# A change to a kernel

A Trainium2 kernel in raw Bass. Each change is traced through the code before it is run; then its result is given, and at the end why.

## The inputs

From the reference program:

~~~python
kernel_name = 'mk_decoder_postln_d2_seqx_r8_01f5c1'
~~~

The reference program's inputs, by name, type and shape:

~~~text
x: float32 [32, 128, 128]
ctx_1024: float32 [32, 128, 128]
L0_attn_Wq: float32 [24, 128]
L0_attn_Wk: float32 [24, 128]
L0_attn_Wv: float32 [128, 128]
L0_attn_Wo: float32 [128, 128]
L0_attn_scale: float32 []
L0_xattn_ln_gamma: float32 [128]
L0_xattn_ln_beta: float32 [128]
L0_xattn_w_q: float32 [128, 1024]
L0_xattn_w_kv: float32 [128, 2048]
L0_xattn_w_out: float32 [1024, 128]
L0_xattn_b_out: float32 [128]
L0_xattn_gate: float32 [1]
L0_ffn_router_w: float32 [128, 8]
L0_ffn_gate_proj: float32 [8, 128, 352]
L0_ffn_up_proj: float32 [8, 128, 352]
L0_ffn_down_proj: float32 [8, 352, 128]
L1_attn_W_in: float32 [400, 128]
L1_attn_conv_w: float32 [384, 4]
L1_attn_conv_b: float32 [384]
L1_attn_A_param: float32 [16]
L1_attn_dt_bias: float32 [16]
L1_attn_W_out: float32 [128, 128]
L1_xattn_Wq_c: float32 [128, 128]
L1_xattn_bq_c: float32 [128]
L1_xattn_Wk_s: float32 [128, 128]
L1_xattn_bk_s: float32 [128]
L1_xattn_Wv_s: float32 [128, 128]
L1_xattn_bv_s: float32 [128]
L1_xattn_Wq_s: float32 [128, 128]
L1_xattn_bq_s: float32 [128]
L1_xattn_Wk_c: float32 [128, 128]
L1_xattn_bk_c: float32 [128]
L1_xattn_Wv_c: float32 [128, 128]
L1_xattn_bv_c: float32 [128]
L1_xattn_Wg: float32 [128, 256]
L1_xattn_bg: float32 [128]
L1_ffn_Wr: float32 [128, 8]
L1_ffn_br: float32 [8]
L1_ffn_W1: float32 [8, 128, 512]
L1_ffn_b1: float32 [8, 512]
L1_ffn_W2: float32 [8, 512, 128]
L1_ffn_b2: float32 [8, 128]
~~~

## The kernel

This version passes the check below. Parts that the changes do not touch are left out, as marked.

~~~python
from contextlib import ExitStack
import numpy as np
import concourse.bass as bass
from concourse import mybir
F32 = mybir.dt.float32
F32R = mybir.dt.float32r
BF16 = mybir.dt.bfloat16
I32 = mybir.dt.int32
U32 = mybir.dt.uint32
ALU = mybir.AluOpType
ACT = mybir.ActivationFunctionType
AX = mybir.AxisListType
NB = 32
HB = 16
NT = 39
EPS = 1e-5
NEG = -1e38
WE = 1152
# ... lines 19 to 25 left out
C_E, C_DD, C_MQ, C_MK, C_N0 = 0, 256, 512, 513, 514
C_ID, C_MASK, C_N1 = 514, 642, 770
C_TRI, C_ONE, C_MASKS = 770, 898, 1026
C_SEL = 1154
C_HM = C_SEL + 1024
# ... lines 31 to 34 left out
C_N = C_J + 40
# ... lines 36 to 68 left out
    def add(self, eng, fn, wait, inc, step=1):
        waits = []
        for t in wait:
            if t is not None and self.seen.get((eng, t[0]), 0) < t[1]:
                self.seen[(eng, t[0])] = t[1]
                waits.append(t)
        if inc is not None:
            inc = (inc.split(".")[0] if step == 1 else inc) + "." + eng
        if inc is not None and inc not in self.sems:
            self.sems[inc] = self.ctx.enter_context(self.nc.semaphore(inc.replace(".", "_")))
            self.count[inc] = 0
        self.q[eng].append((waits, fn, inc, step))
        if inc is None:
            return None
        self.count[inc] += step
        return (inc, self.count[inc])
    def play(self, eng, e):
        for waits, fn, inc, step in self.q[eng]:
# ... lines 87 to 91 left out
def build(nc, a, out, stop="F"):
    with ExitStack() as ctx:
        P = Prog(nc, ctx)
        def mm(o, lhsT, rhs, start=True, stop=True, wait=(), inc=None):
            return P.add("pe", lambda e: e.matmul(o, lhsT, rhs, start=start, stop=stop,
                                                  skip_group_check=True), wait, inc)
        def tp(o, i, wait=(), inc=None):
            return P.add("pe", lambda e: e.transpose(o, i, ident), wait, inc)
        def tt(o, x, y, op, wait=(), inc=None, eng="dve"):
            return P.add(eng, lambda e: e.tensor_tensor(o, x, y, op), wait, inc)
# ... lines 102 to 105 left out
        def stt(o, x, s, y, op0, op1, wait=(), inc=None):
            return P.add("dve", lambda e: e.scalar_tensor_tensor(out=o, in0=x, scalar=s, in1=y, op0=op0, op1=op1),
                         wait, inc)
        def red(o, x, op, wait=(), inc=None, neg=False):
            return P.add("dve", lambda e: e.tensor_reduce(o, x, AX.X, op, negate=neg), wait, inc)
        def scan(o, x, y, wait=(), inc=None):
            return P.add("dve", lambda e: e.tensor_tensor_scan(o, x, y, 0.0, ALU.mult, ALU.add), wait, inc)
        def cp(o, x, wait=(), inc=None, eng="dve"):
            if eng == "act":
                return P.add("act", lambda e: e.activation(o, x, ACT.Copy), wait, inc)
            return P.add(eng, lambda e: e.tensor_copy(o, x), wait, inc)
        def rcp(o, x, wait=(), inc=None):
            return P.add("dve", lambda e: e.reciprocal(o, x), wait, inc)
        def act(o, x, f, wait=(), inc=None, bias=0.0, scale=1.0, accum=None):
            if accum is None:
                return P.add("act", lambda e: e.activation(o, x, f, bias=bias, scale=scale), wait, inc)
            return P.add("act", lambda e: e.activation(o, x, f, bias=bias, scale=scale, accum_out=accum), wait, inc)
        def fill(o, v, wait=(), inc=None, eng="dve"):
            return P.add(eng, lambda e: e.memset(o, v), wait, inc)
        def dma(o, x, wait=(), inc=None, eng="sp"):
            return P.add(eng, lambda e: e.dma_start(o, x), wait, inc, 16)
        top = [nc.sbuf_base + (-nc.sbuf_base) % 64]
        def at(name, cols, dt=F32, off=None):
            size = cols * (2 if dt == BF16 else 4)
            size += -size % 64
            if off is None:
                off = top[0]
                top[0] += size
            return nc.alloc_sbuf_tensor_at(name, [128, cols], dt, offset=off)
# ... lines 135 to 139 left out
        r0 = top[0]
        XT = at("XT", NB * 128)[:, :]
        CT = at("CT", NB * 128)[:, :]
        KON = at("KON", C_N)[:, :]
        PAR = at("PAR", S_N + 64)[:, :]
        ident = KON[:, C_ID:C_ID + 128]
        identb = at("identb", 128, BF16)[:, :]
        maskb = at("maskb", 512, BF16)[:, :]
        masksb = at("masksb", 512, BF16)[:, :]
# ... lines 149 to 157 left out
        r2 = region(12288)
        QB = [at(f"QB{i}", 4096, off=r2 + 16384 * i)[:, :].rearrange("p (h t) -> p h t", h=16) for i in range(2)]
        VB = [at(f"VB{i}", 2048, off=r2 + 32768 + 8192 * i)[:, :].rearrange("p (b d) -> p b d", b=2) for i in range(2)]
        HI = [at(f"HI{i}", 512, F32R, off=r2 + 40960 + 2048 * i)[:, :] for i in range(2)]
        KS = [at(f"KS{i}", 512, F32R, off=r2 + 45056 + 2048 * i)[:, :] for i in range(2)]
        WFt = at("WFt", 8 * WF, off=r2)[:, :]
        r3 = region(2048 + 1024 + 1024)
        AL = at("AL", 2048, F32R, off=r3)[:, :].rearrange("p (h c) -> p h c", h=16)
# ... lines 166 to 169 left out
        WQA = at("WQA", 256, off=r4)[:, :].rearrange("p (t c) -> p t c", t=2)
        WKA = at("WKA", 256, off=r4 + 1024)[:, :].rearrange("p (t c) -> p t c", t=2)
        WVA = at("WVA", 256, off=r4 + 2048)[:, :]
        AHI = at("AHI", 2048, F32R, off=r4 + 8192)[:, :].rearrange("p (h c) -> p h c", h=16)
        WOA = at("WOA", 256, off=r4 + 3072)[:, :].rearrange("p (t c) -> p t c", t=2)
# ... lines 175 to 186 stand in the diff
        SW = at("SW", 16)[:, :]
        o_bt = top[0]
        BT = at("BT", 128)[:, :]
        BTZ = at("BTZ", 128)[:, :]
        RTE = at("RTE", 360)[:, :]
        PS = [ctx.enter_context(nc.psum_tensor(f"bank{i}", [128, 512], F32)) for i in range(8)]
        bank = [t[:, :] for t in PS]
        rel = {}
        def last(key):
            return rel.get(key, [])
        WQR = at("WQR", 128, off=r3 + 12288)[:, :]
        t_kon0 = dma(KON[0:128, 0:C_N0], a["kon"][:, 0:C_N0], inc="ld.kon0", eng="act")
# ... lines 199 to 214 left out
        t_mf = stt(MF[0:24, :], KON[0:24, C_E:C_E + 256], PAR[0:24, S_SCALE:S_SCALE + 1],
                   KON[0:24, C_DD:C_DD + 256], ALU.mult, ALU.add, wait=[t_par, t_kon0], inc="A.mf")
        t = mm(bank[7][:, 0:256], WQR[0:24, :], MF[0:24, :], wait=[t_mf, t_wqr], inc="A.wq")
        t_wq = cp(WQA, bank[7][:, 0:256].rearrange("p (t c) -> p t c", t=2), wait=[t], inc="A.wqc")
        rel["Y"] = [t_wq]
        t_mfr = t
        cp(identb, ident, wait=[t_kon1], inc="k.bf")
        for j in range(4):
            t_bf = cp(maskb[:, 128 * j:128 * j + 128], KON[:, C_MASK:C_MASK + 128], inc="k.bf")
        t_sw = fill(SW[:, 0:1], -0.5, inc="k.sw", eng="pool")
        nln = [0]
        def ln_stats(z, wait):
            k = nln[0] % 12
            nln[0] += 1
            t = P.add("dve", lambda e: e.bn_stats(ST[k][:, 0:6], z), list(wait) + last(("ln", k)), "ln.st")
            t = P.add("dve", lambda e: e.bn_aggr(MV[k][:, 0:2], ST[k][:, 0:6]), [t], "ln.ag")
            t = ts(MV[k][:, 2:3], MV[k][:, 1:2], EPS, None, ALU.add, wait=[t], inc="ln.ep")
            t = tt(MV[k][:, 3:4], MV[k][:, 2:3], SW[:, 0:1], ALU.pow, wait=[t, t_sw], inc="ln.pw", eng="pool")
            return k, t
        def ln_apply(o, z, st, wait, inc):
            k, t = st
            t = ts(o, z, MV[k][:, 0:1], MV[k][:, 3:4], ALU.subtract, ALU.mult, wait=list(wait) + [t], inc=inc)
# ... lines 237 to 265 stand in the diff
            k = ring[nM[0] % len(ring)]
            nM[0] += 1
            return k
        tA = {}
        def A_q(c, t):
            g = mm(bank[3], WQA[:, t, :], XT[:, 512 * c:512 * c + 512], wait=[t_wq, t_xt[c]] + last("P"), inc="A.q")
            tA["qh", c, t] = cp(HI[0], bank[3], wait=[g] + last(("HI", 0)), inc="A.hi", eng="act")
        def A_q2(c, t):
            g = stt(QA[c % 2][:, t, :], HI[0], KON[:, C_MQ:C_MQ + 1], bank[3], ALU.mult, ALU.add,
                    wait=[tA["qh", c, t]] + last(("QA", c % 2)), inc="A.qc")
            rel["P"] = rel[("HI", 0)] = [g]
            tA["q", c, t] = g
        def A_k(c, t):
            g = mm(bank[3], WKA[:, t, :], XT[:, 512 * c:512 * c + 512], wait=[t_wk, t_xt[c]] + last("P"), inc="A.k")
            tA["kh", c, t] = cp(HI[1], bank[3], wait=[g] + last(("HI", 1)), inc="A.hi", eng="act")
        def A_k2(c, t):
            g = stt(KS[t], HI[1], KON[:, C_MK:C_MK + 1], bank[3], ALU.mult, ALU.add,
                    wait=[tA["kh", c, t]] + last(("KS", t)), inc="A.kc")
            rel["P"] = rel[("HI", 1)] = [g]
            for j in range(4):
                r = slice(32 * j, 32 * j + 32)
                src = KS[t][r, :].rearrange("p (b s) -> p b s", b=4)
                if c == 0:
                    k = cp(KB[0][r, t, :, j, :], src, wait=[g, t_kb[0]], inc="A.kd")
                else:
                    k = dma(KB[c % 2][r, t, :, j, :].bitcast(F32), src.bitcast(F32),
                            wait=[g, t_kb[c % 2]] + last(("KB", c % 2)), inc=f"A.kd{c % 2}{t}")
            rel[("KS", t)] = [k]
            tA["k", c, t] = k
        def A_v(b):
            m = m_bank()
            g = mm(bank[m][:, 0:256], XT[:, 128 * b:128 * b + 128], WVA, wait=[t_wv, t_xt[b // 4]] + last(("M", m)),
                   inc="A.v")
            rel[("XT", b)] = [g]
            g = cp(VA[b % 4], bank[m][:, 0:256], wait=[g] + last(("VA", b % 4)), inc="A.vc", eng="act")
            rel[("M", m)] = [g]
            tA["v", b] = g
        def A_S(u):
            b, t = u // 2, u % 2
            c = b // 4
            sb = bank[u % 2]
            mm(sb, identb, maskb, start=True, stop=False,
               wait=[t_bf, tA["q", c, t], tA["k", c, t]] + last(("S", u % 2)))
# ... lines 309 to 320 left out
        def A_T(u):
            tb = bank[(2, 6)[u % 2]]
            g = sm_tp("A", u, tb, tA["n", u], last(("T", u % 2)))
            g = cp(PT[u % 3], tb.rearrange("p (j s) -> p j s", j=4), wait=[g] + last(("PT", u % 3)), inc="A.pt",
                   eng="act")
            rel[("T", u % 2)] = [g]
            tA["pt", u] = g
        def A_AV(u):
            b, t = u // 2, u % 2
            for j in range(4):
                g = mm(bank[4][32 * j:32 * j + 32, 128 * t:128 * t + 128],
                       VA[b % 4][:, 128 * t + 32 * j:128 * t + 32 * j + 32], PT[u % 3][:, j, :],
                       wait=([tA["pt", u], tA["v", b]] + (last("O") if t == 0 else [])) if j == 0 else (),
                       inc="A.av" if j == 3 else None)
            rel[("PT", u % 3)] = [g]
            if t == 1:
                rel[("VA", b % 4)] = [g]
                g = cp(OT[b % 2][:, 0:256], bank[4][:, 0:256], wait=[g] + last(("OT", b % 2)), inc="A.ot", eng="dve")
                rel["O"] = [g]
                tA["ot", b] = g
        def A_out(b):
# ... lines 342 to 346 left out
            g = tt(X[:, b, :], bank[7][:, 0:128], X[:, b, :], ALU.add, wait=[g, t_x[b // 4]], inc="A.z")
# ... lines 348 to 353 left out
        def A_ln2(b):
            g = ln_apply(XH[b % 4], X[:, b, :], tA["ln2", b], last(("XH", b % 4)), "A.xh")
            tA["xh", b] = g
            tA["xb", b] = tt(X[:, b, :], X[:, b, :], BT, ALU.add, wait=[g, t_bt], inc="A.xb", eng="pool")
        def A_xn(b):
            m = 7
            g = tp(bank[m][:, 0:128], XH[b % 4], wait=[tA["xh", b]] + last("Y"), inc="A.xt")
            rel[("XH", b % 4)] = [g]
            tA["xt_pe"] = g
            g = ts(XT[:, 128 * b:128 * b + 128], bank[m][:, 0:128], PAR[:, S_GAMMA:S_GAMMA + 1],
                   PAR[:, S_BETA:S_BETA + 1], ALU.mult, ALU.add, wait=[g] + last(("XT", b)), inc="A.xn")
# ... lines 365 to 371 left out
        t_tg = act(PAR[:, S_N:S_N + 1], PAR[:, S_GATE:S_GATE + 1], ACT.Tanh, wait=[t_par], inc="B.tg")
        t_bt = ts(BT, BT, PAR[:, S_N:S_N + 1], None, ALU.mult, wait=[t_tg, t_bo], inc="B.bt")
        def B_ah(k):
            m = m_bank()
            for j in range(4):
                h = 4 * k + j
                g = mm(bank[m][:, 128 * j:128 * j + 128], WQT[:, h, :], WKT[:, h, :],
                       wait=([t_wqt, t_wkt] + last(("M", m))) if j == 0 else (), inc="B.ah" if j == 3 else None)
            rel["WQT"] = [g]
            x = bank[m].rearrange("p (h c) -> p h c", h=4)
            g = act(AHI[:, 4 * k:4 * k + 4, :], x, ACT.Copy, scale=0.125, wait=[g], inc="B.ahc")
            g = stt(AL[:, 4 * k:4 * k + 4, :], x, 0.125, AHI[:, 4 * k:4 * k + 4, :], ALU.mult, ALU.subtract, wait=[g],
                    inc="B.ahc")
            rel[("M", m)] = [g]
            tA["ah", k] = g
        tB = {}
        def parts(o, x, wait):
            g = cp(o[0], x, wait=wait, inc="B.hi", eng="act")
            return tt(o[1], x, o[0], ALU.subtract, wait=[g], inc="B.lo", eng="pool")
        def mm3(o, lhsT, rhs, wait, inc):
            mm(o, lhsT[0], rhs[0], start=True, stop=False, wait=wait)
            mm(o, lhsT[0], rhs[1], start=False, stop=False)
            return mm(o, lhsT[1], rhs[0], start=False, stop=True, inc=inc)
        def B_parts(c):
            k, n = c % 2, slice(256 * c, 256 * c + 256)
            tB["xr", c] = parts((XR[k][:, 0, :], XR[k][:, 1, :]), XT[:, n],
                                [tA["xn", 2 * c], tA["xn", 2 * c + 1]] + last(("XR", k)))
            tB["cr", c] = parts((CR[k][:, 0, :], CR[k][:, 1, :]), CT[:, n], [t_ct] + last(("CR", k)))
        def B_q(c, k):
            m = m_bank()
            for j in range(2):
                h = 2 * k + j
                g = mm3(bank[m][:, 256 * j:256 * j + 256], (AHI[:, h, :], AL[:, h, :]),
                        (XR[c % 2][:, 0, :], XR[c % 2][:, 1, :]),
                        ([tA["ah", h // 4], tB["xr", c]] + last(("M", m))) if j == 0 else (), "B.q" if j else None)
            rel[("XR", c % 2)] = [g]
            g = cp(QB[c % 2][:, 2 * k:2 * k + 2, :], bank[m].rearrange("p (h t) -> p h t", h=2),
                   wait=[g] + last(("QB", c % 2)) + last("WQT"), inc="B.qc", eng="act" if k % 2 else "dve")
            rel[("M", m)] = [g]
            tB["q", c, k] = g
        def B_v(c, k):
# ... lines 413 to 417 left out
            g = cp(VB[c % 2][:, k // 2, n], bank[m],
                   wait=[g] + last(("VB", c % 2)), inc="B.vc", eng="act" if k % 2 else "dve")
            rel[("M", m)] = [g]
            tB["v", c, k] = g
# ... lines 422 to 425 left out
        NU = 2 * NB
        sched = {}
        for c in range(1, 8):
            for n, (fn, t) in enumerate(((A_k, 0), (A_k, 1), (A_q, 0), (A_q, 1))):
                sched[max(8 * c - 9 + 2 * n, n)] = (fn, c, t)
        def A_tail(i):
            for fn, lag in ((A_xn, 13), (A_ln2, 11), (A_ln, 9), (A_out, 8)):
# ... lines 433 to 439 stand in the diff
            if i < NU:
                if i % 2 == 0:
                    A_v(i // 2)
            if i == 9:
                t_wqt = dma(WQT, a["wqT"], inc="ld.wqt")
                t_wkt = dma(WKT, a["wkT"], inc="ld.wkt")
                t_ct = dma(CT, a["cT"], inc="ld.ct")
                t_kon = dma(KON[:, C_N1:C_N], a["kon"][:, C_N1:C_N], inc="ld.kon")
                t_wvb = dma(WVB, a["wvb"], wait=[t_mfr], inc="ld.wvb")
                t_wob = dma(WOB, a["wob"], wait=[t_mfr], inc="ld.wob")
            if i in (27, 31, 35, 39):
# ... lines 451 to 460 stand in the diff
                (A_k2 if fn is A_k else A_q2)(c, t)
            if i in sched:
                fn, c, t = sched[i]
# ... lines 464 to 477 stand in the diff
        rel[("VB", 1)] = last(("HI", 0)) + last(("HI", 1)) + last(("KS", 0)) + last(("KS", 1))
        rel[("M", 6)] = last(("T", 1))
        rel[("T", 1)] = last("P")
        ring.append(6)
        for j in range(4):
            cp(masksb[:, 128 * j:128 * j + 128], KON[:, C_MASKS:C_MASKS + 128], wait=[t_kon], eng="act")
        cp(trib, KON[:, C_TRI:C_TRI + 128], eng="act")
        t_bf2 = cp(oneb, KON[:, C_ONE:C_ONE + 128], inc="k.bf", eng="act")
        def B_S(u):
            c, bb, hq = u // 8, (u // 4) % 2, u % 4
            b = 2 * c + bb
            sb = bank[u % 2]
            for j in range(4):
                h = 4 * hq + j
                g = mm(sb[:, 128 * j:128 * j + 128], QB[c % 2][:, h, 128 * bb:128 * bb + 128],
                       CT[:, 128 * b:128 * b + 128],
                       wait=([t_ct, tB["q", c, 2 * hq], tB["q", c, 2 * hq + 1]] + last(("S", u % 2)))
# ... lines 495 to 504 left out
        def B_T(u):
            tb = bank[2 + u % 2]
            g = sm_tp("B", u, tb, tB["n", u], last(("T", u % 2)))
            g = cp(PT[u % 3], tb.rearrange("p (j s) -> p j s", j=4), wait=[g] + last(("PT", u % 3)), inc="B.pt",
# ... lines 509 to 511 left out
        def B_AV(u):
            c, bb, hq = u // 8, (u // 4) % 2, u % 4
            b = 2 * c + bb
            for j in range(4):
                h = 4 * hq + j
                g = mm(bank[4][64 * (j % 2):64 * (j % 2) + 64, 128 * (j // 2):128 * (j // 2) + 128],
                       VB[c % 2][:, bb, 64 * h:64 * h + 64], PT[u % 3][:, j, :],
                       wait=([tB["pt", u], tB["v", c, 2 * bb + hq // 2]] + last("O")) if j == 0 else (),
# ... lines 520 to 524 left out
            g = cp(OT[b % 2][:, 256 * hq:256 * hq + 256], bank[4][:, 0:256],
                   wait=[g] + (last(("OT", b % 2)) if hq == 0 else []), inc="B.ot", eng="dve")
# ... lines 527 to 563 left out
        XS = [at(f"XS{k}", 128, off=r4 + 11264 + 512 * k)[:, :] for k in range(4)]
        YS = [at(f"YS{k}", 128, off=r4 + 13312 + 512 * k)[:, :] for k in range(4)]
        XST = [at(f"XST{k}", 128, off=r4 + 15360 + 512 * k)[:, :] for k in range(2)]
        NTI = at("NTI", 8, I32)[:, :]
        xs = [nc.dram_tensor(f"xs{h}", [NT * 128, 128], F32, kind="Internal").ap() for h in range(2)]
# ... lines 569 to 572 left out
        tC = {}
        def route(h):
# ... lines 575 to 623 left out
            g = scan(incl, KON[:, C_RST:C_RST + 128], cnt, wait=[g], inc=n)
            yield
            g = tt(off, incl, cnt, ALU.subtract, wait=[g], inc=n)
# ... lines 627 to 631 left out
            g = cp(nt, NTI, wait=[g], inc=n)
            yield
            g = scan(tend, KON[:, C_ONE:C_ONE + 8], nt, wait=[g], inc=n)
            g = tt(tst, tend, nt, ALU.subtract, wait=[g], inc=n)
            yield
            g = ts(tst, tst, 128.0, None, ALU.mult, wait=[g], inc=n)
            g = tt(eb(off), eb(off), tst.unsqueeze(2).broadcast_to((128, 8, HB)), ALU.add, wait=[g], inc=n)
            yield
            g = tt(v3(excl), v3(excl), off.rearrange("p (e b) -> p b e", b=HB), ALU.add, wait=[g], inc=n)
            yield
            for k, oh in enumerate((oh1, oh2)):
                g = tt(t1, oh, v3(excl), ALU.mult, wait=[g], inc=n)
                yield
                g = red(RV[:, 10, :], t1, ALU.add, wait=[g], inc=n)
                g = cp(POS[h][:, k, :], RV[:, 10, :], wait=[g], inc=n)
                yield
            tC["pos", h] = g
            te = RTE[0:1, 0:NT * 8].rearrange("p (j e) -> p j e", e=8)
            g = tt(te, KON[0:1, C_J:C_J + NT].unsqueeze(2).broadcast_to((1, NT, 8)),
                   tend[0:1, :].unsqueeze(1).broadcast_to((1, NT, 8)), ALU.is_ge, wait=[g], inc=n)
            yield
            g = red(RTE[0:1, 320:320 + NT], te, ALU.add, wait=[g], inc=n)
            yield
            g = ts(TE[h][0:1, 0:NT], RTE[0:1, 320:320 + NT], 7.0, None, ALU.min, wait=[g], inc=n)
# ... lines 656 to 658 left out
        def scatter(h):
            for b in range(HB * h, HB * h + HB):
                for k in range(2):
                    idx = POS[h][:, k, b - HB * h:b - HB * h + 1]
                    tC["sc", h] = P.add("pool", lambda e, idx=idx, b=b: e.indirect_dma_start(
                        xs[h], bass.IndirectOffsetOnAxis(ap=idx, axis=0), X[:, b, :], None),
                        [tC["pos", h], tB["x2", b], t_xz[h]], f"C.sc{h}", 16)
                    yield
        NU = 4 * NB
        todo = []
        def steps(gens):
            for g in gens:
# ... lines 671 to 678 stand in the diff
            if 1 <= i <= NU:
                B_norm(i - 1)
            if i < NU:
                if i % 8 == 0 and i // 8 + 1 < NB // 2:
                    todo = jobs(i // 8 + 1)
                if i % 8 == 4 and i // 8 + 2 < NB // 2:
                    B_parts(i // 8 + 2)
                if i == NU - 8:
                    t_wc.append(dma(WCt[:, 0:3072], a["we"][:, 0:3072],
# ... lines 688 to 708 left out
        WS = [at(f"WS{k}", WE, off=r3 + 4608 * k)[:, :] for k in range(3)]
# ... lines 710 to 712 left out
        b_end = [tB["r", NB - 1], tB["ot", NB - 1], tB["y_pe"]]
        regs = {}
        def staged(o, w, width, idx, wait, inc):
            def fn(e):
# ... lines 717 to 719 left out
                v = e.snap(regs["r"], min_val=0, max_val=7)
                return e.tensor_copy(o, w[:, bass.ds(v * width, width)])
            return P.add("dve", fn, wait, inc)
        def C_load(t):
            h, j, k = t // NT, t % NT, t % 4
# ... lines 725 to 739 stand in the diff
                for f in range(3):
                    g = mm(bank[bk][:, 128 * f:128 * f + 128], WS[t % 3][:, 384 * u + 128 * f:384 * u + 128 * f + 128],
                           XST[t % 2], wait=([tC["xt", t], tC["ws", t]] + last(("GU", bk))) if f == 0 else (),
                           inc="C.gu" if f == 2 else None)
                if u == 0:
                    s = act(HS[t % 2], bank[bk][:, 0:384], ACT.Silu, wait=[g] + last(("HS", t % 2)), inc="C.si")
                    rel[("GU", bk)] = [s]
            rel[("XST", t % 2)] = [g]
            g = tt(AC[t % 2], HS[t % 2], bank[3 + t % 2][:, 0:384], ALU.mult, wait=[s, g] + last(("AC", t % 2)),
                   inc="C.ac")
            rel[("GU", 3 + t % 2)] = [g]
            rel[("HS", t % 2)] = [g]
            tC["ac", t] = g
        def C_D(t):
            h, j = t // NT, t % NT
            for f in range(3):
                g = mm(bank[7][:, 0:128], AC[t % 2][:, 128 * f:128 * f + 128],
                       WS[t % 3][:, 768 + 128 * f:768 + 128 * f + 128], start=(f == 0), stop=(f == 2),
                       wait=([tC["ac", t]] + last("CY")) if f == 0 else (), inc="C.d" if f == 2 else None)
            rel[("WS", t % 3)] = [g]
            rel[("AC", t % 2)] = [g]
            tC["d_pe"] = g
            k = t % 4
            g = cp(YS[k], bank[7][:, 0:128], wait=[g] + last(("YS", k)), inc="C.yc", eng="act")
            rel["CY"] = [g]
            tC["y_act"] = g
            g = dma(ys[h][128 * j:128 * j + 128, :], YS[k], wait=[g], inc=f"C.ys{k}", eng="act")
            rel[("YS", k)] = [g]
            tC["ys", h, k] = g
        rel["DT"], rel["CY"] = last(("S", 0)), last("Y")
        for k, key in ((1, ("S", 1)), (2, ("T", 0)), (3, ("T", 1)), (4, "O")):
            rel[("GU", k)] = last(key)
        def experts(beside):
            n = 2 * NT
# ... lines 774 to 785 stand in the diff
            for n in range(2):
                idx = POS[h][:, n, b - HB * h:b - HB * h + 1]
                g = P.add("pool", lambda e, idx=idx, n=n: e.indirect_dma_start(
                    GA[k][:, n, :], None, ys[h], bass.IndirectOffsetOnAxis(ap=idx, axis=0)),
                    [tC["ys", h, q] for q in range(4)] + last(("GA", k)), f"C.ga{k}", 16)
            return g
        def combine(b, g):
            h, k = b // HB, b % 4
            g = stt(X[:, b, :], GA[k][:, 0, :], WR[h][:, 0, b % HB:b % HB + 1], X[:, b, :], ALU.mult, ALU.add,
                    wait=[g], inc="C.z")
            g = stt(X[:, b, :], GA[k][:, 1, :], WR[h][:, 1, b % HB:b % HB + 1], X[:, b, :], ALU.mult, ALU.add,
                    wait=[g], inc="C.z")
            rel[("GA", k)] = [g]
            return ln_stats(X[:, b, :], [g])
        bg = steps([lambda: route(1), lambda: scatter(1)])
        CU = at("CU", 2048, off=r0)[0:16, :].rearrange("p (h l) -> p h l", h=16)
        XP = at("XP", 3 * 132, off=r0 + 8192)[:, :].rearrange("p (k s) -> p k s", k=3)
        CO = at("CO", 384, off=r0 + 9792)[:, :].rearrange("p (k s) -> p k s", k=3)
        XTK = at("XTK", 128, off=r0 + 11328)[:, :]
        CUT = at("CUT", 16, off=r0 + 11840)[:, :]
        WDT = at("WDT", 1024, off=r0 + 12288)[:, :].rearrange("p (b c) -> p b c", b=8)
        CM = at("CM", 2048, off=r2 + 33024)[:, :].rearrange("p (h l) -> p h l", h=16)
# ... lines 808 to 814 stand in the diff
        DW = [at(f"DW{k}", 128, off=o_bt if k == 3 else None)[:, :] for k in range(4)]
        DO = [at(f"DO{k}", 256, off=r3 + 14336 + 1024 * k)[:, :].rearrange("p (j s) -> p j s", j=2) for k in range(2)]
        WX = at("WX", 1024, off=r4)[:, :].rearrange("p (k c) -> p k c", k=8)
        SEL = KON[:, C_SEL:C_SEL + 1024].rearrange("p (b c) -> p b c", b=8)
        ones = KON[:, C_ONE:C_ONE + 128]
        t_win = dma(WIN, a["win"], wait=b_end + [tB["av_pe"]], inc="ld.win", eng="act")
        t_wdt = dma(WDT, a["wdt"], wait=b_end, inc="ld.wdt", eng="act")
        t_wod = dma(WOD, a["wod"], wait=b_end + [tB["av_pe"]], inc="ld.wod", eng="act")
        t_wf = dma(WFt, a["wf"], wait=b_end + [tB["av_pe"]], inc="ld.wf", eng="act")
        t_xp = fill(XP, 0.0, wait=b_end, inc="D.xp", eng="pool")
        tD = {}
        queue, squeue = [], []
        def D_tp(b):
            m = m_bank()
            g = tp(bank[m][:, 0:128], X[:, b, :], wait=[tC["x3", b]] + last(("M", m)), inc="D.xt")
            g = cp(X3T[b % 4], bank[m][:, 0:128], wait=[g, tB["av_pe"]] + last(("X3T", b % 4)), inc="D.xtc", eng="act")
            rel[("M", m)] = [g]
            tD["x3t", b] = g
        def D_dt(b):
            g = mm(bank[0][:, 0:128], WDT[:, b % 8, :], X3T[b % 4], start=(b % 8 == 0), stop=(b % 8 == 7),
                   wait=[tD["x3t", b], t_wdt] + (last("DT") if b % 8 == 0 else []), inc="D.dt")
            rel[("X3T", b % 4)] = [g]
            tD["dt", b] = g
        def D_conv():
            m = m_bank()
            for k in range(3):
                g = mm(bank[m][:, 128 * k:128 * k + 128], WIN[:, k, :], X3T[0],
                       wait=([tD["x3t", 0], t_win] + last(("M", m))) if k == 0 else (), inc="D.in" if k == 2 else None)
            rel[("X3T", 0)] = [g]
            g = cp(XP[:, :, 3:131], bank[m][:, 0:384].rearrange("p (k s) -> p k s", k=3), wait=[g, t_xp], inc="S")
            rel[("M", m)] = [g]
            tD["conv"] = g
        def ssd():
            g = tD["conv"]
            for k in range(3):
                w = S_CW + 4 * k
                g = ts(CO[:, k, :], XP[:, k, 0:128], PAR[:, w:w + 1], PAR[:, S_CB + k:S_CB + k + 1], ALU.mult, ALU.add,
                       wait=[g, t_xp], inc="S")
# ... lines 853 to 869 stand in the diff
            m = m_bank()
            q = P.add("pe", lambda e: e.transpose(bank[m][:, 0:16], DW[2][0:16, :], ident[0:16, 0:16]),
                      [tD["cum", 0]] + last(("M", m)), "S")
            q = ts(CUT, bank[m][:, 0:16], -1.0, None, ALU.mult, wait=[q], inc="S")
# ... lines 874 to 901 stand in the diff
            y = cp(Y0T, bank[m][:, 0:128], wait=[y], inc="S")
            rel[("M", m)] = [y]
            tD["y0"] = y
            yield
        def dgroup(g):
            n = "D.n"
            x = stt(DW[1], RN[g], -1.0, RN[g], ALU.mult, ALU.max, wait=[tD["dtb", g]] + last("DW"), inc=n)
            yield
            x = act(DW[1], DW[1], ACT.Exp, scale=-1.0, wait=[x], inc=n)
            x = act(DW[1], DW[1], ACT.Ln, bias=1.0, wait=[x], inc=n)
            yield
            x = stt(DW[0], RN[g], 0.0, DW[1], ALU.max, ALU.add, wait=[x], inc=n)
            x = ts(DW[0], DW[0], PAR[:, S_AP:S_AP + 1], None, ALU.mult, wait=[x], inc=n)
            yield
            x = scan(DW[2], ones, DW[0], wait=[x] + last("DW2"), inc=n)
            tD["cum", g] = x
            yield
            y = act(DW[1], DW[2], ACT.Exp, wait=[x], inc=n)
            x = act(DW[0], DW[2], ACT.Exp, scale=-1.0, wait=[x], inc=n)
            yield
            rel["DW2"] = [x]
            x = scan(DW[3], ones, DW[0], wait=[x, tA["xb", NB - 1]], inc=n)
            yield
            x = tt(DW[1], DW[1], DW[3], ALU.mult, wait=[x, y], inc=n)
            x = rcp(RN[g], DW[1], wait=[x, tB["y_pe"]], inc=n)
# ... lines 927 to 954 left out
        def from_queue():
            for q in (queue, squeue):
                if q and next(q[0], "end") == "end":
                    q.pop(0)
        def D_expand(v):
            m = m_bank()
            for j in range(2):
                b = 2 * v + j
                g = mm(bank[m][:, 128 * j:128 * j + 128], SEL[:, b % 8, :], RN[b // 8],
                       wait=([tD["rn", b // 8]] + last(("M", m))) if j == 0 else (), inc="D.e" if j else None)
            g = tt(DO[v % 2], bank[m][:, 0:256].rearrange("p (j s) -> p j s", j=2),
                   Y0T.unsqueeze(1).broadcast_to((128, 2, 128)), ALU.mult,
                   wait=[g, tD["y0"], tB["y_pe"]] + last(("DO", v % 2)), inc="D.o")
            rel[("M", m)] = [g]
            tD["o", v] = g
        def D_out(v):
            m = m_bank()
            for j in range(2):
                g = mm(bank[m][:, 128 * j:128 * j + 128], DO[v % 2][:, j, :], WOD,
                       wait=([tD["o", v], t_wod] + last(("M", m))) if j == 0 else (), inc="D.y" if j else None)
            rel[("DO", v % 2)] = [g]
            x = X[:, 2 * v:2 * v + 2, :]
            g = tt(x, bank[m][:, 0:256].rearrange("p (j s) -> p j s", j=2), x, ALU.add,
                   wait=[g] + [tC["x3", 2 * v + j] for j in range(2)] + [tD["x3t", 2 * v + j] for j in range(2)],
# ... lines 979 to 982 left out
        def D_ln(v):
            for b in (2 * v, 2 * v + 1):
                tD["x4", b] = ln_apply(X[:, b, :], X[:, b, :], tD["ln", b], [], "D.x4")
        def D_x4t(v):
            m = m_bank()
            for j in range(2):
                g = tp(bank[m][:, 128 * j:128 * j + 128], X[:, 2 * v + j, :],
                       wait=([tD["x4", 2 * v], tD["x4", 2 * v + 1]] + last(("M", m))) if j == 0 else (),
                       inc="D.x4t" if j else None)
            g = cp(XT[:, 256 * v:256 * v + 256], bank[m][:, 0:256],
                   wait=[g, tD["y0"], tD["rn", 3] if v >= 12 else None], inc="D.x4c", eng="act")
            rel[("M", m)] = [g]
            tD["x4t", v] = g
        fr = front(range(HB))
        def beside(i):
            if i < NT - 1:
                next(bg, None)
                next(bg, None)
            elif i == NT - 1:
                for _ in bg:
                    pass
                tD["wx"] = dma(WX, a["wx"], wait=[tC["te", 1]] + last("route"), inc="ld.wx", eng="act")
# ... lines 1005 to 1013 stand in the diff
        D_next = [0]
        experts(beside)
        assert D_next[0] >= NB // 4 + 3, D_next
        if stop == "C":
            finish(P, nc, dma, X, out, [tC["x3", b] for b in range(HB)] + [t_wod, t_wf, tD["wx"]])
# ... lines 1019 to 1034 left out
        t_nbg = ts(PAR[:, S_N + 1:S_N + 2], PAR[:, S_BG:S_BG + 1], 0.5, None, ALU.mult, wait=[t_par], inc="E.nbg")
# ... lines 1036 to 1038 left out
        def E_qk(v):
# ... lines 1040 to 1046 left out
            g0 = ts(EQ[r][:, 0, :], bank[m][:, 0:256], par(S_BQC), SCL, ALU.add, ALU.mult,
                    wait=[g] + last(("EQ", r)) + c_end, inc="E.qc")
# ... lines 1049 to 1053 left out
            act(EQ[r][:, 2, :], bank[m][:, 0:256], ACT.Identity, bias=par(S_BKS), wait=[g] + last(("EQ", r)) + c_end)
# ... lines 1055 to 1068 left out
        def E_S(v):
            sb, r = bank[1], v % 3
# ... lines 1071 to 1238 left out
def finish(P, nc, dma, X, out, toks, done=None):
# ... lines 1240 to 1327 left out
~~~

## The check

Each version is built for the chip and then run in the instruction-level simulator with its race detector on. The run must end, and the outputs must be finite and agree with the reference within bounds. A version can fail by a data race, a semaphore race, a deadlock, NaN or inf, wrong values, a read of memory that it has not written, or a refusal by the build. The simulator fills memory that was never written with NaN and refuses most reads of bytes that still belong to an earlier tile.

## Change 1, to the kernel above

~~~diff
--- before.py
+++ after.py
@@ -175,12 +175,14 @@
         QA = [at(f"QA{i}", 1024, F32R, off=r2 + 16384 + 4096 * i)[:, :].rearrange("p (t n) -> p t n", t=2) for i in range(2)]
         VA = [at(f"VA{i}", 256, off=r2 + 24576 + 1024 * i)[:, :] for i in range(4)]
         PP = [at(f"PP{i}", 512)[:, :].rearrange("p (j s) -> p j s", j=4) for i in range(4)]
+        PP += [at(f"PP{i}", 512, off=r2 + 28672 + 2048 * (i - 4))[:, :].rearrange("p (j s) -> p j s", j=4) for i in (4, 5)]
+        depth = {"A": 6, "B": 4, "E": 4}
         PT = [at(f"PT{i}", 512)[:, :].rearrange("p (j s) -> p j s", j=4) for i in range(3)]
         o_ot = top[0]
         OT = [at(f"OT{i}", 1024)[:, :] for i in range(2)]
-        SM = at("SM", 16)[:, :].rearrange("p (k j) -> p k j", k=4)
-        MX = at("MX", 16)[:, :].rearrange("p (k j) -> p k j", k=4)
-        RS = at("RS", 16)[:, :].rearrange("p (k j) -> p k j", k=4)
+        SM = at("SM", 24)[:, :].rearrange("p (k j) -> p k j", k=6)
+        MX = at("MX", 24)[:, :].rearrange("p (k j) -> p k j", k=6)
+        RS = at("RS", 24)[:, :].rearrange("p (k j) -> p k j", k=6)
         ST = [at(f"ST{i}", 8)[:, :] for i in range(12)]
         MV = [at(f"MV{i}", 4)[:, :] for i in range(12)]
         XH = [at(f"XH{i}", 128)[:, :] for i in range(4)]
@@ -237,29 +239,34 @@
             rel[("ln", k)] = [t]
             return t
         def sm_max(ph, u, sb, t_s):
-            return red(MX[:, u % 4, :], sb, ALU.max, wait=[t_s] + last(("MX", u % 4)), inc=ph + ".max", neg=True)
+            k = u % depth[ph]
+            return red(MX[:, k, :], sb, ALU.max, wait=[t_s] + last(("MX", k)), inc=ph + ".max", neg=True)
         def sm_exp(ph, u, sb, t_m):
+            k = u % depth[ph]
             for j in range(4):
-                t = act(PP[u % 4][:, j, :], sb[:, j, :], ACT.Exp, bias=MX[:, u % 4, j:j + 1],
-                        accum=SM[:, u % 4, j:j + 1],
-                        wait=([t_m] + last(("PP", u % 4)) + last(("SM", u % 4))) if j == 0 else (),
+                t = act(PP[k][:, j, :], sb[:, j, :], ACT.Exp, bias=MX[:, k, j:j + 1],
+                        accum=SM[:, k, j:j + 1],
+                        wait=([t_m] + last(("PP", k)) + last(("SM", k))) if j == 0 else (),
                         inc=ph + ".exp")
-            rel[("MX", u % 4)] = [t]
+            rel[("MX", k)] = [t]
             return t
         def sm_rec(ph, u, t_e):
-            t = rcp(RS[:, u % 4, :], SM[:, u % 4, :], wait=[t_e] + last(("RS", u % 4)), inc=ph + ".rec")
-            rel[("SM", u % 4)] = [t]
+            k = u % depth[ph]
+            t = rcp(RS[:, k, :], SM[:, k, :], wait=[t_e] + last(("RS", k)), inc=ph + ".rec")
+            rel[("SM", k)] = [t]
             return t
         def sm_nrm(ph, u, t_r):
-            t = tt(PP[u % 4], PP[u % 4], RS[:, u % 4, :].unsqueeze(2).broadcast_to((128, 4, 128)), ALU.mult,
+            k = u % depth[ph]
+            t = tt(PP[k], PP[k], RS[:, k, :].unsqueeze(2).broadcast_to((128, 4, 128)), ALU.mult,
                    wait=[t_r], inc=ph + ".nrm", eng="pool")
-            rel[("RS", u % 4)] = [t]
+            rel[("RS", k)] = [t]
             return t
         def sm_tp(ph, u, tb, t_n, free):
+            k = u % depth[ph]
             for j in range(4):
-                t = tp(tb[:, 128 * j:128 * j + 128], PP[u % 4][:, j, :], wait=([t_n] + free) if j == 0 else (),
+                t = tp(tb[:, 128 * j:128 * j + 128], PP[k][:, j, :], wait=([t_n] + free) if j == 0 else (),
                        inc=ph + ".tp" if j == 3 else None)
-            rel[("PP", u % 4)] = [t]
+            rel[("PP", k)] = [t]
             return t
         nM, ring = [0], [5]
         def m_bank():
@@ -433,7 +440,7 @@
                 j = i - lag
                 if j >= 0 and j % 2 == 0 and j // 2 < NB:
                     fn(j // 2)
-        NA = NU + 5
+        NA = NU + 6
         for i in range(NA):
             if i < NU:
                 A_S(i)
@@ -451,10 +458,10 @@
                 B_ah((27, 31, 35, 39).index(i))
             if i == 50:
                 t_wob = ts(WOB, WOB, PAR[:, S_N:S_N + 1], None, ALU.mult, wait=[t_tg, t_wob], inc="B.wob", eng="pool")
-            if 3 <= i < NU + 3:
-                A_T(i - 3)
-            if 5 <= i < NU + 5:
-                A_AV(i - 5)
+            if 4 <= i < NU + 4:
+                A_T(i - 4)
+            if 6 <= i < NU + 6:
+                A_AV(i - 6)
             A_tail(i)
             if i - 1 in sched:
                 fn, c, t = sched[i - 1]
@@ -464,14 +471,14 @@
                 fn(c, t)
             if 1 <= i <= NU:
                 A_norm(i - 1)
-            if i == NU - 8:
+            if i == NU - 7:
                 for k in (0, 1):
                     rel[("XR", k)] = rel[("CR", k)] = last(("KB", 0))
                 tB["wv"] = parts((WVH, WVL), WVB, [t_wvb] + last(("KB", 0)))
                 B_parts(0)
                 B_parts(1)
                 first_jobs = jobs(0)
-            elif i > NU - 8:
+            elif i > NU - 7:
                 first_jobs.pop(0)()
         a_pe = last(("VA", (NB - 1) % 4)) + last(("KB", 1))
         rel[("QB", 1)] = a_pe + last(("VA", 2))
@@ -671,8 +678,8 @@
                 yield from g()
         t_wc = [dma(WCt[:, 3072:8 * WE], a["we"][:, 3072:8 * WE], wait=a_pe, inc="ld.wc0")]
         bg = steps([lambda: route(0), lambda: scatter(0)])
-        for i in range(NU + 14):
-            if i < 14:
+        for i in range(NU + 15):
+            if i < 13:
                 A_tail(NA + i)
             if i < NU:
                 B_S(i)
@@ -725,15 +732,16 @@
             tC["xs", t] = dma(XS[k], xs[h][128 * j:128 * j + 128, :],
                                  wait=[tC["sc", h]] + q_end + last(("XS", k)), inc=f"C.xs{k}")
         def C_T(t):
+            bk = 1 + t % 2
+            g = tp(bank[bk][:, 384:512], XS[t % 4], wait=[tC["xs", t]] + last(("GU", bk)), inc="C.t")
+            rel[("XS", t % 4)] = [g]
+            g = cp(XST[t % 2], bank[bk][:, 384:512], wait=[g] + last(("XST", t % 2)), inc="C.tc", eng="act")
+            rel[("GU", bk)] = [g]
+            tC["xt", t] = g
+        def C_W(t):
             h, j = t // NT, t % NT
-            m = m_bank()
-            g = tp(bank[m][:, 0:128], XS[t % 4], wait=[tC["xs", t]] + last(("M", m)), inc="C.t")
-            rel[("XS", t % 4)] = [g]
-            g = cp(XST[t % 2], bank[m][:, 0:128], wait=[g] + last(("XST", t % 2)), inc="C.tc", eng="act")
-            rel[("M", m)] = [g]
-            tC["xt", t] = g
             tC["ws", t] = staged(WS[t % 3], WCt, WE, TE[h][0:1, j:j + 1],
-                                    [tC["te", h]] + t_wc + last(("WS", t % 3)) + b_end, "C.ws")
+                                 [tC["te", h]] + t_wc + last(("WS", t % 3)) + b_end, "C.ws")
         def C_GU(t):
             for u in range(2):
                 bk = 1 + 2 * u + t % 2
@@ -774,12 +782,14 @@
             for i in range(n + 4):
                 if i < n:
                     C_load(i)
+                if 3 <= i < n + 3:
+                    C_GU(i - 3)
                 if 2 <= i < n + 2:
                     C_T(i - 2)
-                if 3 <= i < n + 3:
-                    C_GU(i - 3)
                 if i >= 4:
                     C_D(i - 4)
+                if 1 <= i < n + 1:
+                    C_W(i - 1)
                 beside(i)
         def gather(b):
             h, k = b // HB, b % 4
@@ -808,7 +818,7 @@
         X3T = [at(f"X3T{k}", 128, off=r2 + 41216 + 512 * k)[:, :] for k in range(4)]
         WIN = at("WIN", 384, off=r2 + 43264)[:, :].rearrange("p (k c) -> p k c", k=3)
         WOD = at("WOD", 128, off=r2 + 44800)[:, :]
-        EL = at("EL", 512, off=r2 + 45312)[:, :].rearrange("p (j l) -> p j l", j=4)
+        EL = PP[0:3]
         Y0 = at("Y0", 128, off=r2 + 47360)[:, :]
         Y0T = at("Y0T", 128, off=r2 + 47872)[:, :]
         RN = [at(f"RN{g}", 128, off=o_ot + 6144 + 512 * g)[:, :] for g in range(4)]
@@ -853,17 +863,18 @@
                 for i in range(1, 4):
                     g = stt(CO[:, k, :], XP[:, k, i:i + 128], PAR[:, w + i:w + i + 1], CO[:, k, :], ALU.mult, ALU.add,
                             wait=[g], inc="S")
-                    yield
-            while ("cum", 0) not in tD:
+                if k == 0:
+                    c = tt(CM, CO[:, 0, :].unsqueeze(1).broadcast_to((128, 16, 128)),
+                           KON[:, C_HM:C_HM + 16].unsqueeze(2).broadcast_to((128, 16, 128)), ALU.mult,
+                           wait=[g, tB["av_pe"]], inc="S", eng="pool")
                 yield
-            c = tt(CM, CO[:, 0, :].unsqueeze(1).broadcast_to((128, 16, 128)),
-                   KON[:, C_HM:C_HM + 16].unsqueeze(2).broadcast_to((128, 16, 128)), ALU.mult,
-                   wait=[g, tB["av_pe"]], inc="S", eng="pool")
             m = m_bank()
             k = tp(bank[m][:, 0:128], CO[:, 2, :], wait=[g] + last(("M", m)), inc="S")
             k = cp(XTK, bank[m][:, 0:128], wait=[k], inc="S")
             rel[("M", m)] = [k]
             yield
+            while ("cum", 0) not in tD:
+                yield
             u = tt(CU, DW[2][0:16, :].unsqueeze(1).broadcast_to((16, 16, 128)),
                    KON[0:16, C_I16:C_I16 + 16].unsqueeze(2).broadcast_to((16, 16, 128)), ALU.mult,
                    wait=[tD["cum", 0], t_kon] + b_end, inc="S")
@@ -874,28 +885,34 @@
             rel[("M", m)] = [q]
             rel["DW2"] = [q, u]
             yield
-            for hg in range(4):
-                m = m_bank()
-                mm(bank[m], identb, masksb, start=True, stop=False, wait=[t_bf2] + last(("M", m)))
-                d = mm(bank[m], ones[0:16, :], CU[:, 4 * hg:4 * hg + 4, :], start=False, stop=True, wait=[u], inc="S")
-                for j in range(4):
-                    d = act(EL[:, j, :], bank[m][:, 128 * j:128 * j + 128], ACT.Exp,
-                            bias=CUT[:, 4 * hg + j:4 * hg + j + 1], wait=[d, q, tB["av_pe"]] + last("EL"), inc="S")
-                rel[("M", m)] = [d]
-                m = m_bank()
-                w = mm(bank[m], CO[:, 1, :], CM[:, 4 * hg:4 * hg + 4, :], wait=[c, g] + last(("M", m)), inc="S")
-                w = tt(EL, EL, bank[m].rearrange("p (j l) -> p j l", j=4), ALU.mult, wait=[w, d], inc="S")
-                rel[("M", m)] = [w]
-                yield
-                yield
-                m = m_bank()
-                for j in range(4):
-                    h = 4 * hg + j
-                    y = mm(bank[m][:, 8 * j:8 * j + 8], EL[:, j, :], XTK[:, 8 * h:8 * h + 8],
-                           wait=([w, k] + last(("M", m))) if j == 0 else (), inc="S")
-                rel["EL"] = [y]
-                y = cp(Y0[:, 32 * hg:32 * hg + 32], bank[m][:, 0:32], wait=[y, tB["av_pe"]], inc="S")
-                rel[("M", m)] = [y]
+            d, w = {}, {}
+            for n in range(6):
+                if 2 <= n:
+                    hg = n - 2
+                    m = m_bank()
+                    for j in range(4):
+                        h = 4 * hg + j
+                        y = mm(bank[m][:, 8 * j:8 * j + 8], EL[hg % 3][:, j, :], XTK[:, 8 * h:8 * h + 8],
+                               wait=([w[hg], k] + last(("M", m))) if j == 0 else (), inc="S")
+                    rel[("PP", hg % 3)] = [y]
+                    y = cp(Y0[:, 32 * hg:32 * hg + 32], bank[m][:, 0:32], wait=[y, tB["av_pe"]], inc="S")
+                    rel[("M", m)] = [y]
+                if 1 <= n < 5:
+                    hg = n - 1
+                    m = m_bank()
+                    x = mm(bank[m], CO[:, 1, :], CM[:, 4 * hg:4 * hg + 4, :], wait=[c, g] + last(("M", m)), inc="S")
+                    w[hg] = tt(EL[hg % 3], EL[hg % 3], bank[m].rearrange("p (j l) -> p j l", j=4), ALU.mult,
+                               wait=[x, d[hg]], inc="S")
+                    rel[("M", m)] = [w[hg]]
+                if n < 4:
+                    m = m_bank()
+                    mm(bank[m], identb, masksb, start=True, stop=False, wait=[t_bf2] + last(("M", m)))
+                    x = mm(bank[m], ones[0:16, :], CU[:, 4 * n:4 * n + 4, :], start=False, stop=True, wait=[u], inc="S")
+                    for j in range(4):
+                        x = act(EL[n % 3][:, j, :], bank[m][:, 128 * j:128 * j + 128], ACT.Exp,
+                                bias=CUT[:, 4 * n + j:4 * n + j + 1], wait=[x, q] + last(("PP", n % 3)), inc="S")
+                    d[n] = x
+                    rel[("M", m)] = [x]
                 yield
             m = m_bank()
             y = tp(bank[m][:, 0:128], Y0, wait=[y] + last(("M", m)), inc="S")
@@ -1005,9 +1022,8 @@
             elif i >= NT + 4:
                 next(fr, None)
                 from_queue()
-                from_queue()
                 if ("y0" in tD and ("rn", 1) in tD) or D_next[0]:
-                    for n, fn in enumerate((D_expand, D_out, D_ln, D_x4t)):
+                    for fn, n in ((D_x4t, 3), (D_out, 1), (D_ln, 2), (D_expand, 0)):
                         if 0 <= D_next[0] - n < NB // 4:
                             fn(D_next[0] - n)
                     D_next[0] += 1
~~~

### Trace

1. Hunks in diff order.
   - PP gains slots 4 and 5 at r2+28672 and r2+30720, with `depth` A 6, B 4, E 4. SM, MX and RS grow to 24 columns.
   - The sm_* helpers index by `k = u % depth[ph]`.
   - NA becomes NU+6. A_T moves to lag 4 and A_AV to lag 6. The first B_parts move to i == NU-7.
   - Phase B loops to NU+15, with 13 tail trips.
   - C_T transposes into columns 384:512 of bank 1+t%2, and C_W is split off. The expert loop is reordered.
   - EL becomes PP[0:3]. ssd builds CM and XTK earlier and pipelines its four head groups over n = 0..5.
   - `from_queue` is called once per trip, and the D stages are reordered.

2. Do the new PP tiles sit on live bytes? QA covers r2+16384..24576, VA 24576..28672, PP4 28672..30720, PP5 30720..32768, and VB0 starts at 32768. Only QB1 (16384..32768) and the later WFt overlap them among the printed tiles. Some allocations are left out. The printed QB1 guard, `rel[("QB", 1)] = a_pe + last(("VA", 2))`, names no further tenant.
   - a_pe includes the VA3 release, which is the PE matmul of A_AV(63).
   - Slots 4 and 5 are last used by u=58 and u=59, whose transposes stand earlier on PE. The Trainium skill's TensorE page says matmuls start and complete in program order, so that token covers the reads.
   - The writers ACT and Pool come before those transposes through t_n. B_q(1,·) is made only in `jobs(1)`, after this rel is set. WFt waits for b_end, later still.

3. Does depth 6 hand over correctly to depth 4? A's u=60..63 take slots 0..3, so the last release of each low slot belongs to these units. B's u=0 takes slot 0 and waits `last(("PP", 0))`, set by u=60. MX, SM and RS use the same keys. In mid A, u=30 takes slot 0, last read by A_T(24) at i=28, recorded before A_S(30). SM/MX/RS are `[128, 6, 4]` in 24 columns. Each pads from 64 to 128 bytes, +192 in all; the total cannot be formed from the printed lines.

4. Do the new lags keep every token before its use?
   - PT: A_T(u) at i=u+4 needs A_AV(u-3), issued at i=u+3. Present.
   - VA: A_v(b+4) at i=2b+8 needs A_AV(2b+1), issued at i=2b+7. Present by one trip.
   - A_out(b) at i=2b+8 reads tA["ot", b], made at i=2b+7; A_tail also follows A_AV in the body. Present.
   - OT: A_AV(2b+1) needs A_out(b-2), issued at i=2b+4. Present.
   - The last A_AV(63) falls at i=69, inside NA=70.

5. The tail. A_out(31) is at 70, A_ln2(31) at 73, A_xn(31) at 75. Phase B runs `A_tail(NA + i)` for i=0..12, covering 70..82, so nothing is skipped or doubled. `first_jobs.pop(0)()` runs for i=58..69, 12 times; formerly 57..68, also 12. KB0's last reader, A_S(55), is issued before i=57, where its release is copied to XR and CR. The extra B trip, i=142, passes only through the guards printed; lines 688 to 708 are left out.

6. C_T in a shared bank. For t=4 it is issued at i=6 into bank 1, after C_GU(2) at i=5 set `rel[("GU", 1)]` to the silu token. C_T replaces that with its ACT copy, and C_GU(4) at i=7 waits for it. C_GU(3), issued just ahead of C_T(4) in trip i=6, uses banks 2 and 4. So no PE write and ACT read share a bank unordered. DVE reads only banks 3 and 4. The transpose clears bits across bank 1, as the PSUM page describes, but no group is open and each GU matmul starts afresh. For t=0 and 1 the keys come from `rel[("GU", k)] = last(key)`. The operands are fp32, with the output in PSUM.

7. XST and weights. C_T(t) waits for C_GU(t-2), issued at i=t+1. C_W(t) at i=t+1 needs the WS slot of C_D(t-3), issued in that same trip ahead of C_W. C_GU(t) at i=t+3 finds tC["ws", t]. For t=39, C_W is at i=40, and te for half 1 exists after `for _ in bg` at i=38. AC[t%2] was freed by C_D(t-2) at i=t+2.

8. ssd with three EL slots.
   - n=0: exp 0. n=1: product 0, exp 1. n=2: y 0, product 1, exp 2.
   - n=3: y 1, product 2, then exp 3 into slot 0, waiting on `rel[("PP", 0)]` = y 0 from n=2.
   - n=4: y 2, product 3. n=5: y 3.
   
   Each w[hg] and d[hg] exists when read. Before that the slots wait on B's last transposes, so dropping av_pe is covered for this memory. Banks are released through M each time. Whether hidden phase C tiles lie on PP cannot be seen; printed offsets never use PP's address.

9. Early CM and XTK. CM waits g and av_pe, and it covers VB bytes read by PE. XTK lies in XT's bytes, but its chain runs through CO, whose first op waits t_xp, filled after b_end. `c` is assigned at k == 0, before use.

10. DW[2]: could group 1 overwrite it before ssd reads? On the trip that sets ("cum", 0), squeue follows queue, and ssd issues u, q and CUT at once. dgroup(0) later replaces rel["DW2"] with its own ACT token, losing q. That looks like a missing edge. However, CUT on DVE waits q, and group 1's scan is on DVE after CUT, so the sequencer passed q's wait first. u is an earlier DVE read, and group 1's scan waits for its own group's `ts` on DVE, issued after u, which covers u. Closed.

11. D order. At D_next = v: x4t(v-3), out(v-1), ln(v-2), expand(v). x4t reads x4 from the previous trip, and out reads an expand from the previous trip. DO[v%2] was released by out(v-2) a trip earlier. out still precedes ln, so outstanding statistics do not grow.

12. Does the slower queue trip `assert D_next[0] >= NB // 4 + 3`, i.e. 11? beside makes 39 calls, i=43..81, so D must start by i=71. dgroup sets cum on its 4th step and reaches rcp on its 7th. If front takes about one block per call with a few stages, group 1 ends near call 26, i about 68. ssd ends sooner. front's body is left out, so about three trips of slack is an estimate.

13. Could a cycle arise? Every wait names a token made earlier in one build order, and each queue keeps that order, so a wait cycle has no place to form. Compute semaphores are per name and engine, and DMA names are unchanged.

14. Weighing. No certain fault appears. What remains is the hidden pace of front against the assert, and hidden aliases. The riskiest new access is PP4/PP5 under QB1, closed by `rel[("QB", 1)] = a_pe + last(("VA", 2))`. The forecast is a pass.

Verdict before the run: it passes the check (chance of passing: 82 in 100).

### Result

The version failed with a data race.

~~~text
PsumBankConflict: PSUM bank conflict (core 0): PE WRITE(bank6) and the earlier Activation READ(bank6) both use PSUM bank 6, partitions 0-31, and nothing orders them: the earlier instruction is Activation instruction #1325 and engine PE is only synchronized with Activation instructions through #1321.
Prior Instruction I-2767 : ACT Activation wait:S[D_pe]>=23 out=[dt.float32@X3T3_192_set:[[128, 128], [1, 128]]] in=[dt.float32@bank6_set:[[512, 128], [1, 128]], 0, 1, 0] func=ActivationFunctionType.Copy  update:S[D_act]++1
Current Instruction I-17059 :  PE Matmult wait:S[D_dve]>=5 out=[dt.float32@bank6_set:[[512, 128], [1, 16]]] in=[dt.float32@KON_52_set+514:[[2386, 16], [1, 16]], dt.float32@DW2_203_set:[[128, 16], [1, 128]]] start_tensor_calc=True stop_tensor_calc=True is_transpose=True tile_size=(32, 128) tile_position=(0, 0)  update:S[S_pe]++1
~~~

## Trying a fix

The PE instruction is ssd's `e.transpose(bank[m][:, 0:16], DW[2][0:16, :], ...)`: KON+514 is `ident`, and `S[D_dve]>=5` is the wait on `tD["cum", 0]`. The earlier ACT read of bank6 is `D_tp`'s copy into X3T3. The lambda looks up `m` only at `play`, after ssd has rebound it through thirteen more `m_bank()` calls. Its wait `last(("M", m))` and the CUT read took the earlier bank. So the write goes to ssd's final bank, 6, under another bank's token: PE is ordered only through #1321, not #1325. Old and new code both draw thirteen, but the change's single `from_queue()` interleaves them differently, likely ending a lucky match. The repair must bind `m` at creation, which also feeds CUT; an added wait would not. The other printed lambdas capture names not rebound, or defaults.

~~~diff
--- before.py
+++ after.py
@@ -880,5 +880,5 @@
                    wait=[tD["cum", 0], t_kon] + b_end, inc="S")
             m = m_bank()
-            q = P.add("pe", lambda e: e.transpose(bank[m][:, 0:16], DW[2][0:16, :], ident[0:16, 0:16]),
+            q = P.add("pe", lambda e, m=m: e.transpose(bank[m][:, 0:16], DW[2][0:16, :], ident[0:16, 0:16]),
                       [tD["cum", 0]] + last(("M", m)), "S")
             q = ts(CUT, bank[m][:, 0:16], -1.0, None, ALU.mult, wait=[q], inc="S")
~~~

With `m=m` the transpose writes the bank whose release it waited for and which the CUT operation reads, so both the conflict and a wrong CUT vanish. No instruction, wait, token or byte is added. The version already built and reached simulation, so the `D_next` assert and space totals held. What remains is a fault in ssd's pipelined groups or phase E that this early stop hid; the printed PP, DW2 and bank tokens give no sign of one. Chance of passing: 90 in 100.

The patched version passed the check.

The run confirms that binding `m` removes the conflict and that no second fault shows in the check; the patched version was not run on a chip. It cures the fault: the transpose writes the bank that its wait and CUT name. No wait is added and nothing of the change is given up. The try names only the moved draws; the diff also removes the draw that each `C_T` made, and which of these shifts ended the match stays a guess. Its reading of `S[D_dve]>=5` also leans on left-out lines: `dgroup(0)` prints four DVE increments up to `cum`.

## Why change 1 failed

`add` only queues the lambda, and Python looks `m` up when `play` calls it, while `last(("M", m))` and the CUT operands are evaluated at once. The printed ring is `[5]` plus `ring.append(6)`, so with two banks the two readings agree only if an even number of draws separates them. The thirteen in `ssd` are odd, so the other callers had to add an odd number. In the passing kernel they likely did, and nothing else protected the line.

The fault would matter on a chip too. The Trainium skill's PSUM page makes a TensorE write beside a ScalarE read of one bank and quadrant a collision, and CUT reads a bank that this transpose never wrote.

The trace in hindsight. Step 10 stopped short. Its argument about DW[2] looked at this very transpose and closed without asking which bank it writes or whether that is the bank its wait names. The operand sits inside a lambda, while `mm` and `tp` receive theirs as arguments and so bind them at the call. Step 8 wrote "Banks are released through M each time" without asking which `m` each instruction sees when played. Step 6 handled the new banks of `C_T` but did not ask what its missing `m_bank()` does to later draws.

Step 13 argued only about cycles, and step 14's "No certain fault appears" followed from these gaps. The exact parity needs `front`, which is left out; the late binding can be seen in the printed code, and `m=m` alone was enough for the patched version to pass.

To carry over. Where instructions are queued as lambdas and played later, check that every buffer or bank index inside the lambda is bound when queued, or comes from a name that is not rebound before the lambda is played; a change that adds, removes or reorders draws from a shared ring can expose one that agreed only by parity.
